# Cross-attention followed by a softmax-gated expert feed-forward over four batches

A Trainium2 kernel in raw Bass, and a series of changes to it. Each change is traced through the code, then its result is given.

For each of four batches, TensorE projects context and normalised input with operands split into a high part (`high` on ScalarE) and a low remainder (`low` on VectorE), and the sync queue stores the resulting q, k and v parts to DRAM. Attention then runs over sixteen units of four heads: score tiles in `psS`, exponentials on ScalarE, value products in `psO`, and row maxima prepared ahead in `psM` or `psE`. A router and nine experts follow, with most of the first batch's router stages interleaved into the last attention unit. Every engine has its own instruction stream, and counting semaphores alone order the engines. Some semaphores start with increments from the gpsimd block, which mark buffers as free at the outset.

## The inputs

The reference program's inputs, by name, type and shape:

~~~text
x: float32 [4, 512, 256]
ctx_1024: float32 [4, 1024, 256]
g_xattn: float32 [1]
g_ffn: float32 [1]
L0_xattn_Wq: float32 [256, 256]
L0_xattn_bq: float32 [256]
L0_xattn_Wk: float32 [256, 256]
L0_xattn_bk: float32 [256]
L0_xattn_Wv: float32 [256, 256]
L0_xattn_bv: float32 [256]
L0_xattn_Wo: float32 [256, 256]
L0_xattn_bo: float32 [256]
L0_ffn_gate_w: float32 [256, 8]
L0_ffn_gate_b: float32 [8]
L0_ffn_sw1: float32 [1, 256, 512]
L0_ffn_sb1: float32 [1, 512]
L0_ffn_sw2: float32 [1, 256, 256]
L0_ffn_sb2: float32 [1, 256]
L0_ffn_rw1: float32 [8, 256, 512]
L0_ffn_rb1: float32 [8, 512]
L0_ffn_rw2: float32 [8, 256, 256]
L0_ffn_rb2: float32 [8, 256]
~~~

## The kernel

This version passes the check below. Parts that the changes do not touch are left out, as marked.

~~~python
import math
from contextlib import ExitStack
import concourse.bass as bass
from concourse import mybir
F32 = mybir.dt.float32
F32R = mybir.dt.float32r
BF16 = mybir.dt.bfloat16
ALU = mybir.AluOpType
ACT = mybir.ActivationFunctionType
X_AXIS = mybir.AxisListType.X
P = 128
NB, NQ, NK, D = 4, 512, 1024, 256
NH, DH = 16, 16
DT = D // P
QT = NQ // P
KT = NK // P
HG = 4
NG = NH // HG
UNITS = NB * NG
TERMS = ((0, 0), (0, 1), (1, 0), (1, 1), (0, 2), (2, 0))
SROWS = len(TERMS) * DH
MROWS = SROWS + 3
VW = 32
NE = 9
NR = NE - 1
FF = 256
EARLY = 3
WCOLS = DT * 2 * FF + DT * D
BLK = 512
EPS = 1e-5
SCALE = 1.0 / DH ** 0.5
def build(nc, x, ctx_in, gates, wqkv, bqkv, wo, bo, gate_w, gate_b, wexp, b1, b2, ident, tri, out):
    dram = lambda name, shape, dt: nc.dram_tensor(name, shape, dt, kind="Internal").ap()
# ... lines 34 to 38 left out
    with ExitStack() as es:
        sb = lambda name, shape, dt=F32, st=es: st.enter_context(nc.sbuf_tensor(name, shape, dt))
        ps = lambda name, shape, st=es: st.enter_context(nc.psum_tensor(name, shape, F32))
        sem = lambda name: es.enter_context(nc.semaphore(name))
# ... lines 43 to 52 left out
        bq_s = sb("bq_s", [P, 3, DT])
        gb_s = sb("gb_s", [NR, 1])
        gw_raw = sb("gw_raw", [P, DT, NR])
        gwH = sb("gwH", [P, DT, NR], F32R)
        gwL = sb("gwL", [P, DT, NR], F32R)
        blank = sb("blank", [P, 1])
        none = sb("none", [HG * QT, 1])
        stats = sb("stats", [P, QT, 6])
        mv = sb("mv", [P, QT, 2])
        veps = sb("veps", [P, QT])
        std = sb("std", [P, QT])
        rstd = sb("rstd", [P, QT])
        nt = sb("nt", [P, QT])
        sa = ExitStack()
        a_names = [("parts", [P, 3, DT, 3, BLK], BF16), ("vst", [P, 4, 2, NH, VW], F32), ("kf", [P, 2, BLK], F32),
                   ("wA_raw", [P, 3, DT, D], F32), ("ctxt", [P, 2, DT, BLK], F32), ("zA", [P, QT, D], F32),
                   ("wAH", [P, 3, DT, D], F32R), ("wAL", [P, 3, DT, D], F32R), ("tH", [P, 3, DT, BLK], F32R),
                   ("tL", [P, 3, DT, BLK], F32R)]
        parts, vst, kf, wA_raw, ctxt, zA, wAH, wAL, tH, tL = (sb(*a, sa) for a in a_names)
        sa.close()
        nbytes = lambda shape, dt: (2 if dt == BF16 else 4) * math.prod(shape[1:])
        z_names = [("zTH", [P, 2, DT, BLK], F32R), ("zTL", [P, 2, DT, BLK], F32R), ("a_in", [P, QT, D], F32),
                   ("aT", [P, DT, BLK], F32), ("wo_s", [P, DT, D], F32), ("bo_s", [P, D], F32),
# ... lines 76 to 155 left out
        def w1(e, part):
            return (eW1H, eW1L)[part][:, e] if e < EARLY else (lW1H, lW1L)[part][:, e - EARLY]
        def w2(e, part):
            return (eW2H, eW2L)[part][:, e] if e < EARLY else (lW2H, lW2L)[part][:, e - EARLY]
        def cw_of(b):
            return cwT[:, bass.ds(b % 2, 1)].rearrange("e a t -> e (a t)")
        TILES = HG * QT
        FIRST = 12
        REST = TILES - FIRST
        AHEAD = TILES + FIRST
        MAX_TURN = 2
        MAX_COPY = 3
        LEAD = 2
        EARLY_PLACES = [(NB - 2, 1, place) for place in ("v1", "v3", "f0", "f1")]
        EARLY_PLACES += [(NB - 2, 2, place) for place in ("f0", "f1")]
        EARLY_PLACES += [(NB - 1, c, place) for c in range(2) for place in ("v1", "v2", "v3", "f0", "f1")]
        def early_tiles(b, c, place):
            if not isinstance(b, int):
                return []
            return [i for i, where in enumerate(EARLY_PLACES) if where == (b, c, place)]
        def max_tiles(u, step):
            for j in (2 * step, 2 * step + 1):
                yield (j, 1, FIRST + j) if j < REST else (j, 2, j - REST)
        def exists(last, u):
            return not last or u < NG
        block = es.enter_context(nc.Block())
        @block.sync
        def _(sp):
            sp.dma_start(ctxt[:, 0], ctx_in[0, :, 0:BLK].rearrange("(k p) t -> p k t", p=P)).then_inc(ctx_ld[0], 16)
            sp.dma_start(idn[:], ident).then_inc(idn_in, 16)
            sp.dma_start(wA_raw[:, 1:3], wqkv[:, 1:3]).then_inc(wkv_in, 16)
            sp.dma_start(ctxt[:, 1], ctx_in[0, :, BLK:2 * BLK].rearrange("(k p) t -> p k t", p=P)).then_inc(ctx_ld[1], 16)
            sp.dma_start(wA_raw[:, 0], wqkv[:, 0]).then_inc(wq_in, 16)
            sp.dma_start(xs[:, 0:QT, :], x[0].rearrange("(t p) d -> p t d", p=P)).then_inc(x0_in, 16)
            sp.dma_start(tg_in[:], gates).then_inc(consts, 16)
            sp.dma_start(bq_s[:], bqkv).then_inc(consts, 16)
            sp.dma_start(gw_raw[:], gate_w).then_inc(consts, 16)
            sp.dma_start(gb_s[:], gate_b).then_inc(consts, 16)
            sp.dma_start(trimask[:], tri).then_inc(consts, 16)
            for b in range(1, NB):
                sp.dma_start(xs[:, b * QT:(b + 1) * QT, :],
                             x[b].rearrange("(t p) d -> p t d", p=P)).then_inc(x_in, 16)
            def stores(b, load_next, before_last=None):
                if load_next:
                    for h in range(2):
                        sp.wait_ge(t_split, 6 * b + 2 * h + 2)
                        sp.dma_start(ctxt[:, h], ctx_in[b + 1, :, h * BLK:(h + 1) * BLK].rearrange(
                            "(k p) t -> p k t", p=P)).then_inc(ctx_ld[h], 16)
                for c in range(3):
                    if c == 2 and before_last:
                        before_last()
                    if c < 2:
                        for s in range(2):
                            slot = 2 * c + s
                            sp.wait_ge(v_taken, 2 + 4 * b + slot + 1)
                            sp.dma_start(v_pad[b, 2 * slot:2 * slot + 2].rearrange("t p c -> p t c"),
                                         vst[:, slot].rearrange("p t h v -> p t (h v)")).then_inc(v_st[slot], 16)
                    for m in range(DT):
                        sp.wait_ge(k_ok, 2 + 6 * b + 2 * c + m + 1)
                        dst = q_parts[b] if c == 2 else k_parts[b, :, :, c * BLK:(c + 1) * BLK]
                        sp.dma_start(dst[:, m * P:(m + 1) * P, :].rearrange("s p t -> p s t"),
                                     parts[:, c, m]).then_inc(qk_st[c], 16)
            def load_unit(b, u):
                for t, (qp, kp) in enumerate(TERMS):
                    rows = slice(t * DH, (t + 1) * DH)
                    heads = slice(u * HG * DH, (u + 1) * HG * DH)
                    sp.dma_start(qst[rows, u], q_parts[b, qp, heads, :].rearrange("(h d) t -> d h t", d=DH)
                                 ).then_inc(unit_ld[u], 16)
                    sp.dma_start(kst[rows, u], k_parts[b, kp, heads, :].rearrange("(h d) t -> d h t", d=DH)
                                 ).then_inc(unit_ld[u], 16)
            def load_values(b, u):
                sp.dma_start(vt[:, u], v_pad[b, :, :, u * HG * VW:(u + 1) * HG * VW].rearrange("k p c -> p k c")
                             ).then_inc(v_ld[u], 16)
            def load_max(b, u):
                for s in range(3):
                    sp.dma_start(qst[SROWS + s:SROWS + s + 1, u], msb[:, u % 2, s, :]).then_inc(m_ld[u], 16)
            def first_unit():
                for c in range(3):
                    sp.wait_ge(qk_st[c], 32 + 32)
                load_unit(0, 0)
# ... lines 236 to 240 left out
            def first_max():
                sp.wait_ge(mt_split, 1)
                load_max(0, 0)
            stores(NB - 1, False)
            first_max()
            sp.wait_ge(f_full, 6 + 6 * NB)
            for s in range(4):
                sp.wait_ge(v_st[s], 16 + 16)
# ... lines 249 to 258 left out
            def unit_dmas(b, u, last):
                if exists(last, u + 1):
                    sp.wait_ge(mt_split, 4 * b + u + 2)
                    load_max(b, (u + 1) % NG)
                if not last:
                    sp.wait_ge(pv_done, 4 + KT * (4 * b + u + 1))
                    load_unit(b + 1, u)
                    load_values(b + 1, u)
                sp.wait_ge(o_taken, 4 * b + u + 2)
                sp.dma_start(attn[b, :, :, u * HG * DH:(u + 1) * HG * DH], ast[:, u % 2]).then_inc(a_st[u % 2], 16)
# ... lines 269 to 271 left out
            for s in range(2):
                sp.wait_ge(a_st[s], 16 + 16 * (UNITS - NG) // 2)
            sp.dma_start(a_in[:], attn[0]).then_inc(a_ld, 16)
            sp.dma_start(wo_s[:], wo).then_inc(c_in, 16)
            sp.dma_start(bo_s[:], bo).then_inc(c_in, 16)
            sp.dma_start(b1_s[:], b1).then_inc(c_in, 16)
            sp.dma_start(b2_s[:], b2).then_inc(c_in, 16)
            for u in range(NG):
                unit_dmas(NB - 1, u, True)
            for s in range(2):
                sp.wait_ge(a_st[s], 16 + 16 * UNITS // 2)
            def store_weights(b):
                sp.wait_ge(cwt_ok, b + 1)
                cols = bass.ds(b * BLK, BLK)
                sp.dma_start(cw_rows[:, cols], cw_of(b)[0:NR]).then_inc(cw_st, 16)
            def broadcast_weights(b, e):
                sp.wait_ge(g_ok, 2 + 18 * b + (2 * (e - 1) if e > 2 else 0))
                row = cw_rows[e - 1:e, bass.ds(b * BLK, BLK)]
                sp.dma_start(cwb[:, e % 2, :], row.to_broadcast([P, BLK])).then_inc(cwb_ld[e % 2], 16)
            def expert_dmas(b, last):
                for e in range(3, NE):
# ... lines 293 to 304 left out
            store_weights(0)
            sp.wait_ge(ot_full, UNITS)
            sp.wait_ge(cw_st, 16)
            for e in (1, 2):
                broadcast_weights(0, e)
            with sp.Fori(0, NB - 1) as b:
                expert_dmas(b, False)
            expert_dmas(NB - 1, True)
            sp.wait_ge(out_st, 16 + 16 * NB)
            sp.wait_ge(a_ld, 16 * (NB + 1))
        @block.gpsimd
        def _(pool):
            for s, n in ((f_full, 6), (f_taken, 2), (k_ok, 2), (v_taken, 2), (m_free, 2), (e_done, 2),
                         (pv_done, 4), (o_taken, 1), (g_ok, 2), (w2_done, 2), (y_taken, 1), (out_st, 16)):
                pool.sem_inc(s, n)
            for c in range(3):
                pool.sem_inc(qk_st[c], 32)
            for s in range(4):
                pool.sem_inc(v_st[s], 16)
# ... lines 324 to 330 left out
            pool.wait_ge(pads, 1)
            nc.gpsimd.memset(kst[SROWS:MROWS], 1.0).then_inc(ones_k, 1)
            pool.wait_ge(ones_k, 1)
            def split_max(n, parity):
# ... lines 335 to 343 left out
            def third_parts(b):
                for c in range(3):
                    for m in range(DT):
                        pool.wait_ge(r_ok, 6 * b + 2 * c + m + 1)
                        nc.gpsimd.tensor_tensor(parts[:, c, m, 2], kf[:, m], parts[:, c, m, 1],
                                                ALU.subtract).then_inc(k_ok, 1)
            pool.wait_ge(z_ok, 1)
            nc.gpsimd.dma_start(wraw[:, 0], wexp[0]).then_inc(raw_ld[0], 16)
            nc.gpsimd.dma_start(wraw[:, 1], wexp[1]).then_inc(raw_ld[1], 16)
# ... lines 353 to 357 left out
            for s in range(4):
                pool.wait_ge(v_st[s], 16 + 16 * NB)
            pool.wait_ge(f_full, 6 + 6 * NB)
            nc.gpsimd.memset(cwT[:], 1.0).then_inc(cw_ones, 1)
            pool.wait_ge(cw_ones, 1)
            def prepare(e, r, outs):
                nw1 = DT * 2 * FF
# ... lines 365 to 374 left out
            def flat(tensors, e):
                return tuple(t[:, bass.ds(e, 1)].rearrange("p a k c -> p (a k c)") for t in tensors)
# ... lines 377 to 386 left out
            for u in range(NG - 1):
                split_max(4 * (NB - 1) + u + 1, (u + 1) % 2)
            pool.wait_ge(ot_full, UNITS)
            for s in range(2):
                pool.wait_ge(a_st[s], 16 + 16 * UNITS // 2)
            for e in range(EARLY, NE):
                r = e % 2
# ... lines 394 to 398 left out
        def _(act):
            def sqrt_of(n):
                act.wait_ge(var_ok, n)
                nc.scalar.activation(std[:], veps[:], ACT.Sqrt).then_inc(std_ok, 1)
            def weights_high(part):
                nc.scalar.copy(wAH[:, part].rearrange("p a k c -> p (a k c)"),
                               wA_raw[:, part].rearrange("p a k c -> p (a k c)")).then_inc(wA_hi, 1)
            act.wait_ge(wkv_in, 16)
            weights_high(slice(1, 3))
            def high(b, c):
                act.wait_ge(f_full, 6 * b + 2 * c + 2)
                if c < 2:
                    act.wait_ge(ctx_ld[c], 16 * (b + 1))
                for k in range(DT):
                    if c == 2:
                        act.wait_ge(t_full, 2 * b + k + 1)
                    nc.scalar.copy(tH[:, c, k], psT[:, k] if c == 2 else ctxt[:, c, k]).then_inc(t_hi, 1)
            def biased(b, c):
                for m in range(DT):
                    i = 6 * b + 2 * c + m
                    act.wait_ge(f_full, 6 + i + 1)
                    act.wait_ge(k_ok, i + 1)
                    act.wait_ge(qk_st[c], 32 * (b + 1))
                    bias = bq_s[:, 0 if c == 2 else 1, m:m + 1]
                    nc.scalar.activation(kf[:, m], psF[:, m], ACT.Identity, bias=bias)
                    nc.scalar.activation(parts[:, c, m, 0], psF[:, m], ACT.Identity,
                                         bias=bias).then_inc(f_taken, 1)
            def values(b, c):
                for s in range(2):
                    slot = 2 * c + s
                    act.wait_ge(v_full, 4 * b + slot + 1)
                    act.wait_ge(v_st[slot], 16 * (b + 1))
                    nc.scalar.copy(vst[:, slot, :, :, 0:DH], psV[:, s].rearrange("p t (h d) -> p t h d", d=DH)
                                   ).then_inc(v_taken, 1)
            def phase_a(b, last):
                values(b, 0)
                biased(b, 0)
                high(b, 2)
                if not last:
                    sqrt_of(b + 2)
                values(b, 1)
                biased(b, 1)
                if not last:
                    high(b + 1, 0)
                biased(b, 2)
                if not last:
                    high(b + 1, 1)
            def copy_max(n, parity):
                act.wait_ge(mt_full, n + 1)
                nc.scalar.copy(mcp[:], psO[0:TILES, parity, 0:P]).then_inc(mt_copied, 1)
            high(0, 0)
            high(0, 1)
# ... lines 451 to 459 left out
            copy_max(0, 0)
            nc.scalar.activation(tg[:], tg_in[:], ACT.Tanh).then_inc(tanh_ok, 1)
            def exponentials(s, slot, j):
                if j == 0:
                    act.wait_ge(pv_done, s + 1)
                act.wait_ge(s_full, 4 * s + j + 1)
                nc.scalar.activation(pr[:, slot, j], psS[:, j % 2], ACT.Exp, scale=SCALE).then_inc(e_done, 1)
            for s in range(LEAD):
                for j in range(HG):
                    exponentials(s, s % 4, j)
            def unit_exps(b, u, last):
                n = 4 * b + u
                for k in range(KT):
                    ahead = exists(last, u + (k + LEAD) // KT)
                    for j in range(HG):
                        if ahead:
                            exponentials(8 * n + k + LEAD, (k + LEAD) % 4, j)
                        if k == MAX_COPY and j == 0 and exists(last, u + 1):
                            act.wait_ge(mt_split, n + 1)
                            copy_max(n + 1, (u + 1) % 2)
                        if k == KT - 1 and j == 1:
                            act.wait_ge(pv_done, 4 + KT * (n + 1))
                            nc.scalar.copy(osb[:], psO[:, u % 2]).then_inc(o_copied, 1)
                    if last and u == NG - 1 and k in router and k < KT - 1:
                        router[k](0)
            def r_attn(b):
                act.wait_ge(at_full, b + 1)
                for k in range(DT):
                    nc.scalar.activation(aT[:, k], psX[:, k], ACT.Identity,
                                         bias=bq_s[:, 2, k:k + 1]).then_inc(at_ok, 1)
            def r_sqrt(b):
                sqrt_of(NB + 1 + b)
            def r_high(b):
                act.wait_ge(zt_full, b + 1)
                for k in range(DT):
                    nc.scalar.copy(zTH[:, bass.ds(b % 2, 1), k].rearrange("p a c -> p (a c)"), psX[:, k]).then_inc(zt_hi, 1)
            def r_logits(b):
                act.wait_ge(lg_full, b + 1)
                nc.scalar.activation(lT[:], psX[0:NR, 0], ACT.Identity, bias=gb_s[:, 0:1]).then_inc(lg_sb, 1)
            def r_exp(b):
                act.wait_ge(d_ok, b + 1)
                nc.scalar.activation(pt[:, 1], pt[:, 0], ACT.Exp).then_inc(ex_ok, 1)
            def r_cwt(b):
                act.wait_ge(cwt_full, b + 1)
                nc.scalar.copy(cw_of(b)[0:NR], psX[0:NR, 0]).then_inc(cwt_ok, 1)
            router = {0: r_attn, 2: r_sqrt, 3: r_high, 4: r_logits, 5: r_exp, 7: r_cwt}
            with act.Fori(0, NB - 1) as b:
                for u in range(NG):
                    unit_exps(b, u, False)
            for u in range(NG):
                if u == NG - 1:
                    act.wait_ge(c_in, 16 * 4)
                    act.wait_ge(cw_ones, 1)
                unit_exps(NB - 1, u, True)
            def silu(b, e, j):
                act.wait_ge(h_full, 18 * b + 2 * e + j + 1)
                nc.scalar.activation(sil[:, j], psH[:, j, 0], ACT.Silu, bias=b1_s[:, e, j:j + 1]).then_inc(sil_ok, 1)
            def gated_high(b, e, j):
                if j == 0:
                    act.wait_ge(w2_done, 9 * b + (e + 1 if e else 2))
                act.wait_ge(g_ok, 2 + 18 * b + 2 * e + j + 1)
                nc.scalar.copy(gH[:, e % 2, j], g[:, j]).then_inc(gh_ok, 1)
            def sum_copy(b):
                act.wait_ge(w2_done, 2 + 9 * (b + 1))
                for m in range(DT):
                    nc.scalar.copy(yT[:, m], psY[:, m]).then_inc(y_copied, 1)
            for s in range(2):
                act.wait_ge(a_st[s], 16 + 16 * UNITS // 2)
            for j in range(2):
                silu(0, 0, j)
                gated_high(0, 0, j)
                if j == 0:
                    r_cwt(0)
            def experts(b, last):
                for e in range(1, NE):
                    for j in range(2):
                        silu(b, e, j)
                        gated_high(b, e, j)
                    if not last and e - 1 in router:
# ... lines 539 to 550 left out
        def _(dve):
            V = nc.vector
            def chain(ins, value):
                ins.then_inc(dchain, 1)
                dve.wait_ge(dchain, value)
            NORM1, NORM2 = 3, 7
            def variances(rows, base):
                V.memset(blank[:], 0.0)
                for t in range(QT):
                    last = V.bn_stats(stats[:, t], rows(t))
                chain(last, base + 1)
                V.memset(blank[:], 0.0)
                for t in range(QT):
                    last = V.bn_aggr(mv[:, t], stats[:, t])
                chain(last, base + 2)
                V.tensor_scalar(veps[:], mv[:, :, 1], EPS, None, ALU.add).then_inc(var_ok, 1)
            def normalise(rows, dst, done, nth, base):
                dve.wait_ge(std_ok, nth)
# ... lines 569 to 576 left out
                last.then_inc(done, 1)
            def x_rows(b):
                return lambda t: xs[:, bass.ds(b * QT + t, 1)].rearrange("p a d -> p (a d)")
            def low(b, c):
                for k in range(DT):
                    dve.wait_ge(t_hi, 6 * b + 2 * c + k + 1)
                    V.tensor_tensor(tL[:, c, k], psT[:, k] if c == 2 else ctxt[:, c, k], tH[:, c, k].bitcast(F32),
                                    ALU.subtract).then_inc(t_split, 1)
            def early_tile(i):
                dve.wait_ge(m_full, i + 1)
                V.tensor_reduce(mneg[:, 0, i:i + 1], psE, X_AXIS, ALU.max, negate=True).then_inc(m_free, 1)
            def early(b, c, place):
                for i in early_tiles(b, c, place):
                    early_tile(i)
            def second_parts(b, c, base):
                for t in range(QT):
                    early(b, c, f"v{t}")
                for m in range(DT):
                    early(b, c, f"f{m}")
                    dve.wait_ge(f_taken, 2 + 6 * b + 2 * c + m + 1)
                    chain(V.tensor_tensor(kf[:, m], kf[:, m], parts[:, c, m, 0], ALU.subtract), base + m + 1)
                    V.tensor_copy(parts[:, c, m, 1], kf[:, m]).then_inc(r_ok, 1)
            def weights_low(nth, part):
                dve.wait_ge(wA_hi, nth)
                V.tensor_tensor(wAL[:, part].rearrange("p a k c -> p (a k c)"),
                                wA_raw[:, part].rearrange("p a k c -> p (a k c)"),
                                wAH[:, part].bitcast(F32).rearrange("p a k c -> p (a k c)"),
                                ALU.subtract).then_inc(wA_ok, 1)
# ... lines 605 to 611 left out
            A_LINKS = 2 + 5 + 6
            def phase_a(b, last):
                base = b * A_LINKS + 7
                second_parts(b, 0, base)
                low(b, 2)
                if not last:
                    dve.wait_ge(x_in, 16 * (NB - 1))
                    variances(x_rows(b + 1), base + 2)
                    second_parts(b, 1, base + 4)
                    low(b + 1, 0)
                    normalise(x_rows(b + 1), zA, z_ok, b + 2, base + 6)
                    second_parts(b, 2, base + 11)
                    low(b + 1, 1)
                else:
                    second_parts(b, 1, base + 2)
                    second_parts(b, 2, base + 4)
# ... lines 628 to 633 left out
            chain(V.tensor_copy(gwH[:], gw_raw[:]), A0 + 1)
            V.tensor_tensor(gwL[:], gw_raw[:], gwH[:].bitcast(F32), ALU.subtract).then_inc(gw_ok, 1)
            B0 = A0 + 1
            def reduce_tile(t, parity, i):
                dve.wait_ge(m_full, t + 1)
                V.tensor_reduce(mneg[:, parity, i:i + 1], psM[:, i % 2], X_AXIS, ALU.max,
                                negate=True).then_inc(m_free, 1)
            for i in range(FIRST):
                reduce_tile(TILES + i, 1, i)
            B1 = B0
            U_LINKS = 1
            def unit(b, u, last):
                n = 4 * b + u
                links = B1 + U_LINKS * n
                for k in range(KT):
                    for j, off, i in max_tiles(u, k):
                        if exists(last, u + off):
                            reduce_tile(AHEAD + TILES * n + j, (u + off) % 2, i)
                    if last and u == NG - 1 and k in router:
                        f, before = router[k]
                        f(0, links + before)
                dve.wait_ge(ot_full, n + 1)
                dve.wait_ge(o_taken, n + 1)
                o = psO[:, u % 2].rearrange("p (h v) -> p h v", v=VW)
                used = U_LINKS if exists(last, u + 1) else RL + 1
                chain(V.reciprocal(rden[:], o[:, :, DH]), links + used)
                dve.wait_ge(a_st[u % 2], 16 * (2 * b + u // 2 + 1))
                V.tensor_tensor(ast[:, u % 2].rearrange("p t (h d) -> p (t h) d", d=DH), o[:, :, 0:DH],
                                rden[:].unsqueeze(2).to_broadcast([P, QT * HG, DH]), ALU.mult).then_inc(o_taken, 1)
            def r_residual(b, base):
                if not isinstance(b, int):
# ... lines 665 to 673 left out
            def r_norm(b, base):
                normalise(x_rows(b), z2, z2_ok, NB + 1 + b, base)
            def r_low(b, base):
                for k in range(DT):
                    dve.wait_ge(zt_hi, 2 * b + k + 1)
                    V.tensor_tensor(zTL[:, bass.ds(b % 2, 1), k].rearrange("p a c -> p (a c)"), psX[:, k],
                                    zTH[:, bass.ds(b % 2, 1), k].bitcast(F32).rearrange("p a c -> p (a c)"),
                                    ALU.subtract).then_inc(zt_ok, 1)
            def r_shift(b, base):
                dve.wait_ge(lt_full, b + 1)
                lg = psX[:, 1, 0:QT * NR].rearrange("p (t e) -> p t e", e=NR)
                chain(V.tensor_reduce(small[:, 0], lg, X_AXIS, ALU.max, negate=True), base + 1)
                V.tensor_tensor(pt[:, 0], lg, small[:, 0].unsqueeze(2).to_broadcast([P, QT, NR]),
                                ALU.add).then_inc(d_ok, 1)
# ... lines 688 to 709 left out
            router = {1: (r_residual, 0), 2: (r_norm, 4), 3: (r_low, 9), 5: (r_shift, 9), 6: (r_choose, 10)}
            RL = 17
            with dve.Fori(0, NB - 1) as b:
                for u in range(NG):
                    unit(b, u, False)
            for u in range(NG):
                if u == NG - 1:
                    dve.wait_ge(c_in, 16 * 4)
                    dve.wait_ge(tanh_ok, 1)
                    dve.wait_ge(cw_ones, 1)
                unit(NB - 1, u, True)
            C1 = B1 + U_LINKS * (UNITS - 1) + RL + 1
            E_LINKS = 2 * NR + RL
            def gate(b, e, j, value):
                dve.wait_ge(sil_ok, 18 * b + 2 * e + j + 1)
                if e:
# ... lines 726 to 732 left out
            def gated_low(b, e, j):
                dve.wait_ge(gh_ok, 18 * b + 2 * e + j + 1)
                V.tensor_tensor(gL[:, e % 2, j], g[:, j], gH[:, e % 2, j].bitcast(F32),
                                ALU.subtract).then_inc(gl_ok, 1)
            for s in range(2):
                dve.wait_ge(a_st[s], 16 + 16 * UNITS // 2)
            gate(0, 0, 0, 0)
            gate(0, 0, 1, 0)
# ... lines 741 to 766 left out
            with dve.Fori(0, NB - 1) as b:
                experts(b, False)
            experts(NB - 1, True)
        @block.tensor
        def _(pe):
            mm, tr = nc.tensor.matmul, nc.tensor.transpose
            pe.wait_ge(idn_in, 16)
            def turn(b):
                pe.wait_ge(z_ok, b + 1)
                for k in range(DT):
                    for t in range(QT):
                        last = tr(psT[:, k, t * P:(t + 1) * P], zA[:, t, k * P:(k + 1) * P], idn[:])
                    last.then_inc(t_full, 1)
            def turn_max(n, parity, tiles, first=False):
                pe.wait_ge(m_free, 2 + tiles)
                if not first:
                    pe.wait_ge(o_taken, n)
                tr(psO[0:TILES, parity, 0:P], mneg[:, parity], idn[:]).then_inc(mt_full, 1)
            def early(b, c, place):
                for i in early_tiles(b, c, place):
                    if i == 0:
                        pe.wait_ge(unit_ld[0], 16 * 12)
                    else:
                        pe.wait_ge(m_free, 2 + i)
                    h, qt = divmod(i, QT)
                    for half in range(2):
                        last = mm(psE[:, half * BLK:(half + 1) * BLK],
                                  qst[0:SROWS, 0, h, qt * P:(qt + 1) * P],
                                  kst[0:SROWS, 0, h, half * BLK:(half + 1) * BLK], start=True, stop=True)
                    last.then_inc(m_full, 1)
            def project(b, c):
                pe.wait_ge(t_split, 6 * b + 2 * c + 2)
                terms = ((wAH, tH), (wAL, tH), (wAH, tL))
                if c < 2:
                    for t in range(QT):
                        if t % 2 == 0:
                            pe.wait_ge(v_taken, 4 * b + 2 * c + t // 2 + 1)
                        for i, (wt, tt) in enumerate(terms):
                            for k in range(DT):
                                last = mm(psV[:, t // 2, t % 2], tt[:, c, k, t * P:(t + 1) * P], wt[:, 2, k],
                                          start=(i == 0 and k == 0), stop=(i == 2 and k == DT - 1))
                        if t % 2:
                            last.then_inc(v_full, 1)
                        early(b, c, f"v{t}")
                w = 0 if c == 2 else 1
                if c == 2:
                    pe.wait_ge(wA_ok, 2)
                for m in range(DT):
                    pe.wait_ge(f_taken, 6 * b + 2 * c + m + 1)
                    for i, (wt, tt) in enumerate(terms):
                        for k in range(DT):
                            last = mm(psF[:, m], wt[:, w, k, m * P:(m + 1) * P], tt[:, c, k],
                                      start=(i == 0 and k == 0), stop=(i == 2 and k == DT - 1))
                    last.then_inc(f_full, 1)
                    early(b, c, f"f{m}")
                    if m == 0 and c == 2 and isinstance(b, int) and b == NB - 1:
                        turn_max(0, 0, TILES, first=True)
            def phase_a(b, last):
                project(b, 0)
                turn(b)
                project(b, 1)
                project(b, 2)
            pe.wait_ge(wA_ok, 1)
            with pe.Fori(0, NB - 2) as b:
                phase_a(b, False)
            phase_a(NB - 2, False)
            phase_a(NB - 1, True)
            def max_tile(t, slot, i):
                h, qt = divmod(i, QT)
                pe.wait_ge(m_free, t + 1)
                for half in range(2):
                    last = mm(psM[:, i % 2, half * BLK:(half + 1) * BLK],
                              qst[0:SROWS, slot, h, qt * P:(qt + 1) * P],
                              kst[0:SROWS, slot, h, half * BLK:(half + 1) * BLK], start=True, stop=True)
                last.then_inc(m_full, 1)
            def score_tile(s, slot, kt, j):
                pe.wait_ge(e_done, 4 * s + j + 1)
                mm(psS[:, j % 2], kst[:, slot, j, kt * P:(kt + 1) * P], qst[:, slot, j], start=True,
                   stop=True).then_inc(s_full, 1)
            pe.wait_ge(f_taken, 2 + 6 * NB)
            pe.wait_ge(v_taken, 2 + 4 * NB)
            pe.wait_ge(ones_k, 1)
            pe.wait_ge(unit_ld[1], 16 * 12)
            BEFORE = 5
# ... lines 851 to 858 left out
            def values(b, u, k):
                n = 4 * b + u
                if k == 0:
                    pe.wait_ge(mt_copied, n + 1)
                    pe.wait_ge(v_ld[u], 16 * (b + 1))
                pe.wait_ge(e_done, 2 + 4 * (8 * n + k + 1))
                for j in range(HG):
                    last = mm(psO[j * VW:(j + 1) * VW, u % 2], vt[:, u, k, j * VW:(j + 1) * VW], pr[:, k % 4, j],
                              start=(k == 0), stop=(k == KT - 1), skip_group_check=True)
                last.then_inc(pv_done, 1)
            def unit(b, u, last):
                n = 4 * b + u
                for k in range(KT):
                    nxt, kt = divmod(k + LEAD, KT)
                    slot = (u + nxt) % NG
                    ahead = exists(last, u + nxt)
                    tiles = [(j, off, i) for j, off, i in max_tiles(u, k) if exists(last, u + off)]
                    if ahead and kt == 0:
                        pe.wait_ge(m_ld[slot], 48 * (b + 1 + (u + 1) // NG))
                    def score(j):
                        if ahead:
                            score_tile(8 * n + k + LEAD, slot, kt, j)
                    score(0)
                    score(1)
                    values(b, u, k)
                    score(2)
                    score(3)
                    for j, off, i in tiles:
                        if off == 2 and i == 0:
                            pe.wait_ge(unit_ld[(u + 2) % NG], 16 * 12 * (b + 1 + (u + 2) // NG))
                        max_tile(AHEAD + TILES * n + j, (u + off) % NG, i)
                    if k == MAX_TURN and exists(last, u + 1):
                        turn_max(n + 1, (u + 1) % 2, AHEAD + TILES * n + REST)
                    if last and u == NG - 1 and k in during_attention:
                        during_attention[k](0)
                pe.wait_ge(o_copied, n + 1)
                for t in range(QT):
                    fin = tr(psO[:, u % 2, t * P:(t + 1) * P], osb[:, t * P:(t + 1) * P], idn[:])
                fin.then_inc(ot_full, 1)
            def r_attn(b):
                pe.wait_ge(a_ld, 16 * (b + 1))
                if not isinstance(b, int):
                    pe.wait_ge(cwt_ok, b)
                for k in range(DT):
                    for t in range(QT):
                        last = tr(psX[:, k, t * P:(t + 1) * P], a_in[:, t, k * P:(k + 1) * P], idn[:])
                last.then_inc(at_full, 1)
            def r_wo(b):
                pe.wait_ge(at_ok, 2 * b + 2)
                for t in range(QT):
                    for k in range(DT):
                        last = mm(psX[:, t // 2, (t % 2) * D:(t % 2 + 1) * D], aT[:, k, t * P:(t + 1) * P], wo_s[:, k],
                                  start=(k == 0), stop=(k == DT - 1))
                last.then_inc(wo_full, 1)
            def r_turn(b):
                pe.wait_ge(z2_ok, b + 1)
                for k in range(DT):
                    for t in range(QT):
                        last = tr(psX[:, k, t * P:(t + 1) * P], z2[:, t, k * P:(k + 1) * P], idn[:])
                last.then_inc(zt_full, 1)
            def zt(part, b, k):
                return (zTH, zTL)[part][:, bass.ds(b % 2, 1), k].rearrange("p a c -> p (a c)")
            def r_logits(b):
                pe.wait_ge(zt_ok, 2 * b + 2)
                for i, (wt, part) in enumerate(((gwH, 0), (gwL, 0), (gwH, 1))):
                    for k in range(DT):
                        last = mm(psX[0:NR, 0], wt[:, k], zt(part, b, k), start=(i == 0 and k == 0),
                                  stop=(i == 2 and k == DT - 1))
                last.then_inc(lg_full, 1)
            def r_lturn(b):
                pe.wait_ge(lg_sb, b + 1)
                for t in range(QT):
                    last = mm(psX[:, 1, t * NR:(t + 1) * NR], lT[:, t * P:(t + 1) * P], idn[0:NR, 0:NR],
                              start=True, stop=True)
                last.then_inc(lt_full, 1)
            def r_cturn(b):
                pe.wait_ge(cw_ok, b + 1)
                for t in range(QT):
                    last = tr(psX[0:NR, 0, t * P:(t + 1) * P], pt[:, 3, t], idn[:])
                last.then_inc(cwt_full, 1)
            router = {0: r_attn, 1: r_wo, 3: r_turn, 4: r_logits, 5: r_lturn, 7: r_cturn}
            during_attention = {k: router[k] for k in router if k < 7}
            with pe.Fori(0, NB - 1) as b:
                for u in range(NG):
                    unit(b, u, False)
            for u in range(NG):
                if u == NG - 1:
                    pe.wait_ge(c_in, 16 * 4)
                    pe.wait_ge(gw_ok, 1)
                    pe.wait_ge(m_free, 2 + UNITS * TILES)
                unit(NB - 1, u, True)
            def second(b, e, k, stop=False):
                pe.wait_ge(gl_ok, 18 * b + 2 * e + k + 1)
                if e == 0 and k == 0:
                    pe.wait_ge(y_taken, b + 1)
                for m in range(DT):
# ... lines 955 to 959 left out
            def first(b, e, j):
                pe.wait_ge(g_ok, 18 * b + 2 * e + j + 1)
                for ab in range(2):
                    m = 2 * ab + j
                    for i, (wp, zp) in enumerate(((0, 0), (1, 0), (0, 1))):
                        for k in range(DT):
                            last = mm(psH[:, j, ab], w1(e, wp)[:, k, m * P:(m + 1) * P], zt(zp, b, k),
                                      start=(i == 0 and k == 0), stop=(i == 2 and k == DT - 1))
                last.then_inc(h_full, 1)
            def turn_sum(b):
                pe.wait_ge(y_copied, 2 * b + 2)
                for t in range(QT):
                    for m in range(DT):
                        last = tr(psY[:, t // 2, (t % 2) * D + m * P:(t % 2) * D + (m + 1) * P],
                                  yT[:, m, t * P:(t + 1) * P], idn[:])
                last.then_inc(yt_full, 1)
# ... lines 976 to 992 left out
                if not last:
                    first(b + 1, 0, 1)
                turn_sum(b)
            pe.wait_ge(w_ok, 1)
            pe.wait_ge(zt_ok, 2)
            first(0, 0, 0)
            r_cturn(0)
            first(0, 0, 1)
            pe.wait_ge(o_taken, UNITS + 1)
            with pe.Fori(0, NB - 1) as b:
                experts(b, False)
            experts(NB - 1, True)
def kernel(x, ctx_1024, g_xattn, g_ffn, L0_xattn_Wq, L0_xattn_bq, L0_xattn_Wk, L0_xattn_bk, L0_xattn_Wv,
           L0_xattn_bv, L0_xattn_Wo, L0_xattn_bo, L0_ffn_gate_w, L0_ffn_gate_b, L0_ffn_sw1, L0_ffn_sb1,
# ... lines 1007 to 1010 left out
    def rows(w):
        w = np.asarray(w)
        return w.reshape(w.shape[0] // P, P, w.shape[1]).transpose(1, 0, 2)
    def spread(v, n=P):
        return np.broadcast_to(np.asarray(v), (n, np.asarray(v).shape[0]))
    w1 = np.concatenate([np.asarray(L0_ffn_sw1), np.asarray(L0_ffn_rw1)])
    w2 = np.concatenate([np.asarray(L0_ffn_sw2), np.asarray(L0_ffn_rw2)])
    b1 = np.concatenate([np.asarray(L0_ffn_sb1), np.asarray(L0_ffn_rb1)])
    arrays = {
        "x": x, "ctx": np.asarray(ctx_1024).transpose(0, 2, 1),
        "gates": spread(np.concatenate([np.asarray(g_xattn), np.asarray(g_ffn)])),
        "wqkv": np.stack([rows(np.asarray(w).T) for w in (L0_xattn_Wq, L0_xattn_Wk, L0_xattn_Wv)], axis=1),
        "bqkv": np.stack([np.asarray(v).reshape(DT, P).T for v in (L0_xattn_bq, L0_xattn_bk, L0_xattn_bv)], axis=1),
        "wo": rows(np.asarray(L0_xattn_Wo).T), "bo": spread(L0_xattn_bo),
        "gate_w": rows(L0_ffn_gate_w), "gate_b": np.asarray(L0_ffn_gate_b).reshape(NR, 1),
        "wexp": np.stack([np.concatenate([rows(a).reshape(P, -1), rows(c).reshape(P, -1)], axis=1)
                          for a, c in zip(w1, w2)]),
# ... lines 1028 to 1034 left out
    args = [nc.dram_tensor(k, v.shape, mybir.dt.from_np(v.dtype), kind="ExternalInput").ap()
            for k, v in arrays.items()]
    out = nc.dram_tensor("out", (NB, NQ, D), F32, kind="ExternalOutput").ap()
# ... lines 1038 to 1041 left out
~~~

## The check

Each version is built for the chip and then run in the instruction-level simulator with its race detector on. The run must end, and the outputs must be finite and agree with the reference within bounds. A version can fail by a data race (a PSUM bank conflict among them), a semaphore race, a deadlock, NaN or inf, wrong values, a read of memory that it has not written, or a refusal by the build. The simulator fills memory that was never written with NaN and refuses most reads of bytes that still belong to an earlier tile.

## Change 1, to the kernel above

~~~diff
--- before.py
+++ after.py
@@ -198,7 +198,7 @@
             def stores(b, load_next, before_last=None):
                 if load_next:
                     for h in range(2):
-                        sp.wait_ge(t_split, 6 * b + 2 * h + 2)
+                        sp.wait_ge(t_split, 2 + 6 * b + 2 * h + 2)
                         sp.dma_start(ctxt[:, h], ctx_in[b + 1, :, h * BLK:(h + 1) * BLK].rearrange(
                             "(k p) t -> p k t", p=P)).then_inc(ctx_ld[h], 16)
                 for c in range(3):
@@ -314,7 +314,7 @@
             sp.wait_ge(a_ld, 16 * (NB + 1))
         @block.gpsimd
         def _(pool):
-            for s, n in ((f_full, 6), (f_taken, 2), (k_ok, 2), (v_taken, 2), (m_free, 2), (e_done, 2),
+            for s, n in ((f_full, 6), (t_split, 2), (f_taken, 2), (k_ok, 2), (v_taken, 2), (m_free, 2), (e_done, 2),
                          (pv_done, 4), (o_taken, 1), (g_ok, 2), (w2_done, 2), (y_taken, 1), (out_st, 16)):
                 pool.sem_inc(s, n)
             for c in range(3):
@@ -774,6 +774,7 @@
             def turn(b):
                 pe.wait_ge(z_ok, b + 1)
                 for k in range(DT):
+                    pe.wait_ge(t_split, 6 * b + k + 1)
                     for t in range(QT):
                         last = tr(psT[:, k, t * P:(t + 1) * P], zA[:, t, k * P:(k + 1) * P], idn[:])
                     last.then_inc(t_full, 1)
@@ -795,7 +796,7 @@
                                   kst[0:SROWS, 0, h, half * BLK:(half + 1) * BLK], start=True, stop=True)
                     last.then_inc(m_full, 1)
             def project(b, c):
-                pe.wait_ge(t_split, 6 * b + 2 * c + 2)
+                pe.wait_ge(t_split, 2 + 6 * b + 2 * c + 2)
                 terms = ((wAH, tH), (wAL, tH), (wAH, tL))
                 if c < 2:
                     for t in range(QT):
~~~

The change starts t_split at two in the gpsimd block, raises its thresholds in stores and project by two, and makes turn wait on it before each half of psT is rewritten. Two things are to be checked: whether turn's threshold 6 * b + k + 1 implies that low(b - 1, 2) has read psT[:, k], and whether every wait on t_split counts the two initial increments.

`low` adds two to t_split per input, and VectorE's phase_a runs low(b, 2) ahead of low(b + 1, 0). With Pool's two counted, half k of low(b - 1, 2) brings the count to 2 + 6 * (b - 1) + 4 + k + 1 = 6 * b + k + 1, which is turn's threshold. Each `low` waits on t_hi, so `high` has read psT[:, k] as well.

All three thresholds carry the two, so Pool's two must also come before VectorE's. Pool's loop issues f_full's six first, then t_split's two. high(0, 0) and high(0, 1) wait only on f_full and ctx_ld, and their `low` calls only on t_hi, so four VectorE increments can precede Pool's two.

In stores at b = 0, h = 0, t_split >= 4 is met by Pool's two plus low(0, 0), or by low(0, 0) plus low(0, 1). project(0, 0), behind wA_ok, has the same ambiguity. Both groups contain low(0, 0), so on a chip ctxt[:, 0] is free either way; the check's rule against a semaphore race is still broken.

Verdict: it fails with a semaphore race.

Result: the version failed with a semaphore race.

~~~text
SemaphoreRace: SP (I-67) waits for semaphore $123 t_split >= 4, which can be met by Pool (I-638) (incremented it to 2), DVE (I-2477) (incremented it to 3), DVE (I-2479) (incremented it to 4) and also by DVE (I-2477) (incremented it to 3), DVE (I-2479) (incremented it to 4), DVE (I-2481) (incremented it to 5), DVE (I-2483) (incremented it to 6): on hardware the wait may pass after either.
~~~

## Change 2, to the kernel above

~~~diff
--- before.py
+++ after.py
@@ -198,7 +198,7 @@
             def stores(b, load_next, before_last=None):
                 if load_next:
                     for h in range(2):
-                        sp.wait_ge(t_split, 6 * b + 2 * h + 2)
+                        sp.wait_ge(t_split, 2 + 6 * b + 2 * h + 2)
                         sp.dma_start(ctxt[:, h], ctx_in[b + 1, :, h * BLK:(h + 1) * BLK].rearrange(
                             "(k p) t -> p k t", p=P)).then_inc(ctx_ld[h], 16)
                 for c in range(3):
~~~

The change raises by two the t_split count for which stores waits before it loads each half of the next batch's ctxt. Two things are to be checked: whether t_split can reach 6 * b + 2 * h + 4 without any DMA that the sync queue issues after that wait, and whether that count implies that high and low have finished reading ctxt[:, h].

The thresholds in stores are now 6 * b + 4 for h = 0 and 6 * b + 6 for h = 1, the last increments of low(b, 1) and low(b, 2). low(b, 1) uses the ctxt[:, 1] loaded by the opening DMAs or by stores(b - 1). low(b, 2) follows high(b, 2), which reads what turn(b) wrote after project(b, 0). On ScalarE, high(b, 2) stands behind values(b, 0) and biased(b, 0). Their waits `act.wait_ge(v_st[slot], 16 * (b + 1))` and `act.wait_ge(qk_st[c], 32 * (b + 1))` count Pool's initial 16 and 32, so they need no DMA later than those of stores(b - 1). high(b + 1, 0), the first reader of the new context, comes later on ScalarE. The count is therefore reached from work already issued.

t_split counts `low` from zero here. low(b, 0) ends at 6 * b + 2 and low(b, 1) at 6 * b + 4, so each threshold lies two past the reader of its half. Each half of `low` first waits for the matching t_hi, so the copy in `high` is finished too, and the DMA overwrites a ctxt[:, h] with no reader left.

Verdict: it passes the check.

Result: the version passed the check.

## Change 3, to the kernel above

~~~diff
--- before.py
+++ after.py
@@ -65,7 +65,7 @@
         nt = sb("nt", [P, QT])
         sa = ExitStack()
         a_names = [("parts", [P, 3, DT, 3, BLK], BF16), ("vst", [P, 4, 2, NH, VW], F32), ("kf", [P, 2, BLK], F32),
-                   ("wA_raw", [P, 3, DT, D], F32), ("ctxt", [P, 2, DT, BLK], F32), ("zA", [P, QT, D], F32),
+                   ("wA_raw", [P, 3, DT, D], F32), ("ctxt", [P, 2, QT, D], F32), ("zA", [P, QT, D], F32),
                    ("wAH", [P, 3, DT, D], F32R), ("wAL", [P, 3, DT, D], F32R), ("tH", [P, 3, DT, BLK], F32R),
                    ("tL", [P, 3, DT, BLK], F32R)]
         parts, vst, kf, wA_raw, ctxt, zA, wAH, wAL, tH, tL = (sb(*a, sa) for a in a_names)
@@ -181,10 +181,10 @@
         block = es.enter_context(nc.Block())
         @block.sync
         def _(sp):
-            sp.dma_start(ctxt[:, 0], ctx_in[0, :, 0:BLK].rearrange("(k p) t -> p k t", p=P)).then_inc(ctx_ld[0], 16)
+            sp.dma_start(ctxt[:, 0], ctx_in[0, 0:BLK].rearrange("(t p) d -> p t d", p=P)).then_inc(ctx_ld[0], 16)
             sp.dma_start(idn[:], ident).then_inc(idn_in, 16)
             sp.dma_start(wA_raw[:, 1:3], wqkv[:, 1:3]).then_inc(wkv_in, 16)
-            sp.dma_start(ctxt[:, 1], ctx_in[0, :, BLK:2 * BLK].rearrange("(k p) t -> p k t", p=P)).then_inc(ctx_ld[1], 16)
+            sp.dma_start(ctxt[:, 1], ctx_in[0, BLK:2 * BLK].rearrange("(t p) d -> p t d", p=P)).then_inc(ctx_ld[1], 16)
             sp.dma_start(wA_raw[:, 0], wqkv[:, 0]).then_inc(wq_in, 16)
             sp.dma_start(xs[:, 0:QT, :], x[0].rearrange("(t p) d -> p t d", p=P)).then_inc(x0_in, 16)
             sp.dma_start(tg_in[:], gates).then_inc(consts, 16)
@@ -198,9 +198,9 @@
             def stores(b, load_next, before_last=None):
                 if load_next:
                     for h in range(2):
-                        sp.wait_ge(t_split, 6 * b + 2 * h + 2)
-                        sp.dma_start(ctxt[:, h], ctx_in[b + 1, :, h * BLK:(h + 1) * BLK].rearrange(
-                            "(k p) t -> p k t", p=P)).then_inc(ctx_ld[h], 16)
+                        sp.wait_ge(t_full, 6 * b + 2 * h + 2)
+                        sp.dma_start(ctxt[:, h], ctx_in[b + 1, h * BLK:(h + 1) * BLK].rearrange(
+                            "(t p) d -> p t d", p=P)).then_inc(ctx_ld[h], 16)
                 for c in range(3):
                     if c == 2 and before_last:
                         before_last()
@@ -314,7 +314,7 @@
             sp.wait_ge(a_ld, 16 * (NB + 1))
         @block.gpsimd
         def _(pool):
-            for s, n in ((f_full, 6), (f_taken, 2), (k_ok, 2), (v_taken, 2), (m_free, 2), (e_done, 2),
+            for s, n in ((f_full, 6), (t_split, 2), (f_taken, 2), (k_ok, 2), (v_taken, 2), (m_free, 2), (e_done, 2),
                          (pv_done, 4), (o_taken, 1), (g_ok, 2), (w2_done, 2), (y_taken, 1), (out_st, 16)):
                 pool.sem_inc(s, n)
             for c in range(3):
@@ -407,12 +407,9 @@
             weights_high(slice(1, 3))
             def high(b, c):
                 act.wait_ge(f_full, 6 * b + 2 * c + 2)
-                if c < 2:
-                    act.wait_ge(ctx_ld[c], 16 * (b + 1))
                 for k in range(DT):
-                    if c == 2:
-                        act.wait_ge(t_full, 2 * b + k + 1)
-                    nc.scalar.copy(tH[:, c, k], psT[:, k] if c == 2 else ctxt[:, c, k]).then_inc(t_hi, 1)
+                    act.wait_ge(t_full, 6 * b + 2 * c + k + 1)
+                    nc.scalar.copy(tH[:, c, k], psT[:, k]).then_inc(t_hi, 1)
             def biased(b, c):
                 for m in range(DT):
                     i = 6 * b + 2 * c + m
@@ -580,7 +577,7 @@
             def low(b, c):
                 for k in range(DT):
                     dve.wait_ge(t_hi, 6 * b + 2 * c + k + 1)
-                    V.tensor_tensor(tL[:, c, k], psT[:, k] if c == 2 else ctxt[:, c, k], tH[:, c, k].bitcast(F32),
+                    V.tensor_tensor(tL[:, c, k], psT[:, k], tH[:, c, k].bitcast(F32),
                                     ALU.subtract).then_inc(t_split, 1)
             def early_tile(i):
                 dve.wait_ge(m_full, i + 1)
@@ -771,11 +768,16 @@
         def _(pe):
             mm, tr = nc.tensor.matmul, nc.tensor.transpose
             pe.wait_ge(idn_in, 16)
-            def turn(b):
-                pe.wait_ge(z_ok, b + 1)
+            def turn(b, c):
+                src = zA if c == 2 else ctxt[:, c]
+                if c == 2:
+                    pe.wait_ge(z_ok, b + 1)
+                else:
+                    pe.wait_ge(ctx_ld[c], 16 * (b + 1))
                 for k in range(DT):
+                    pe.wait_ge(t_split, 6 * b + 2 * c + k + 1)
                     for t in range(QT):
-                        last = tr(psT[:, k, t * P:(t + 1) * P], zA[:, t, k * P:(k + 1) * P], idn[:])
+                        last = tr(psT[:, k, t * P:(t + 1) * P], src[:, t, k * P:(k + 1) * P], idn[:])
                     last.then_inc(t_full, 1)
             def turn_max(n, parity, tiles, first=False):
                 pe.wait_ge(m_free, 2 + tiles)
@@ -795,7 +797,7 @@
                                   kst[0:SROWS, 0, h, half * BLK:(half + 1) * BLK], start=True, stop=True)
                     last.then_inc(m_full, 1)
             def project(b, c):
-                pe.wait_ge(t_split, 6 * b + 2 * c + 2)
+                pe.wait_ge(t_split, 2 + 6 * b + 2 * c + 2)
                 terms = ((wAH, tH), (wAL, tH), (wAH, tL))
                 if c < 2:
                     for t in range(QT):
@@ -823,9 +825,15 @@
                         turn_max(0, 0, TILES, first=True)
             def phase_a(b, last):
                 project(b, 0)
-                turn(b)
+                turn(b, 2)
                 project(b, 1)
+                if not last:
+                    turn(b + 1, 0)
                 project(b, 2)
+                if not last:
+                    turn(b + 1, 1)
+            turn(0, 0)
+            turn(0, 1)
             pe.wait_ge(wA_ok, 1)
             with pe.Fori(0, NB - 2) as b:
                 phase_a(b, False)
@@ -1017,7 +1025,7 @@
     w2 = np.concatenate([np.asarray(L0_ffn_sw2), np.asarray(L0_ffn_rw2)])
     b1 = np.concatenate([np.asarray(L0_ffn_sb1), np.asarray(L0_ffn_rb1)])
     arrays = {
-        "x": x, "ctx": np.asarray(ctx_1024).transpose(0, 2, 1),
+        "x": x, "ctx": ctx_1024,
         "gates": spread(np.concatenate([np.asarray(g_xattn), np.asarray(g_ffn)])),
         "wqkv": np.stack([rows(np.asarray(w).T) for w in (L0_xattn_Wq, L0_xattn_Wk, L0_xattn_Wv)], axis=1),
         "bqkv": np.stack([np.asarray(v).reshape(DT, P).T for v in (L0_xattn_bq, L0_xattn_bk, L0_xattn_bv)], axis=1),
~~~

The change loads the context untransposed and transposes it on the tensor engine through psT, with t_full now counting all three inputs of a batch, as t_split does. Two things are to be checked: whether turn's t_split wait keeps each psT[:, k] intact until high and low have read it, and whether the order of turn, project, high and low across the engines lets every wait be met.

Each `low` adds two to t_split, which starts at two. Half k of the input before (b, c) brings the count to 2 + (6 * b + 2 * c - 2) + k + 1 = 6 * b + 2 * c + k + 1, exactly turn's threshold. That `low` waited on t_hi, so both readers of psT[:, k] are done. turn(0, 0) waits for 1 and 2; every VectorE increment lies behind t_hi and t_full, so Pool's two come first and meet both.

TensorE runs turn(0, 0) and turn(0, 1), then per batch project(b, 0), turn(b, 2), project(b, 1), turn(b + 1, 0), project(b, 2), turn(b + 1, 1). turn(b, 2) needs low(b, 1), which for b > 0 is behind biased(b - 1, 2). turn(b + 1, 0) needs low(b, 2), behind biased(b, 0). turn(b + 1, 1) needs low(b + 1, 0), behind biased(b, 1). The project and turn feeding each one stand earlier on TensorE.

Loads also fit: stores waits for t_full >= 6 * b + 2 * h + 2, the end of turn(b, h), which now reads ctxt[:, h] in place of `high` and `low`.

Verdict: it passes the check.

Result: the version passed the check.

## Change 4, on top of change 3

~~~diff
--- before.py
+++ after.py
@@ -797,7 +797,7 @@
                                   kst[0:SROWS, 0, h, half * BLK:(half + 1) * BLK], start=True, stop=True)
                     last.then_inc(m_full, 1)
             def project(b, c):
-                pe.wait_ge(t_split, 2 + 6 * b + 2 * c + 2)
+                pe.wait_ge(t_split, 6 * b + 2 * c + 2)
                 terms = ((wAH, tH), (wAL, tH), (wAH, tL))
                 if c < 2:
                     for t in range(QT):
~~~

The change lowers project's t_split threshold by two, while the gpsimd block's two initial increments of t_split stay. Two things are to be checked: whether the t_split waits in the turn calls ahead of project(b, 0) and project(b, 1) imply that low has written tL[:, c], and whether project(NB - 1, 2), with no turn(b + 1, 0) ahead of it, is ordered after low(NB - 1, 2).

t_split reaches 2 + 6 * b + 2 * c + 2 when low(b, c) ends. Ahead of project(b, 0) stands turn(b, 1), whose k = 1 wait is for 6 * b + 4, the end of low(b, 0). Ahead of project(b, 1) stands turn(b, 2), whose last wait is for 6 * b + 6, the end of low(b, 1). For b < 3, ahead of project(b, 2) stands turn(b + 1, 0), whose last wait is for 6 * b + 8, the end of low(b, 2). Those waits already cover what project reads in tL[:, c].

For b = 3, project(3, 2) itself waits for 24 = 2 + 18 + 4, which is only low(3, 1). Its predecessor project(3, 1) carries early tiles: EARLY_PLACES gives (3, 1, "v1") to (3, 1, "f1") the indices 11 to 15. Tile 15 waits `pe.wait_ge(m_free, 2 + i)`, that is 17, or two initial plus fifteen reductions, so early_tile(14) is done. VectorE runs that in second_parts(3, 1), after low(3, 2).

The Trainium skill's PSUM page states that VectorE's queue is strict FIFO. Its VectorE page warns that a read directly behind a write on that engine can be stale, and that a semaphore or one intervening operation removes this. Here early_tile(11) to early_tile(14) follow low(3, 2), each behind m_full for a tile that TensorE starts after the previous reduction. tL[:, 2] is therefore written before project(3, 2) starts.

Verdict: it passes the check.

Result: the version passed the check.

## Change 5, to the kernel above

~~~diff
--- before.py
+++ after.py
@@ -56,6 +56,7 @@
         gwH = sb("gwH", [P, DT, NR], F32R)
         gwL = sb("gwL", [P, DT, NR], F32R)
         blank = sb("blank", [P, 1])
+        warm = sb("warm", [P, 1])
         none = sb("none", [HG * QT, 1])
         stats = sb("stats", [P, QT, 6])
         mv = sb("mv", [P, QT, 2])
@@ -173,6 +174,15 @@
             if not isinstance(b, int):
                 return []
             return [i for i, where in enumerate(EARLY_PLACES) if where == (b, c, place)]
+        TAIL = KT * (UNITS - 2) + 2 + LEAD
+        ROUTER_AT = KT * (NG - 2) + 3
+        def score_bank(s, j):
+            if isinstance(s, int) and s >= TAIL and j >= 2:
+                return psM[:, 1, (j - 2) * NQ:(j - 1) * NQ]
+            return psS[:, j % 2]
+        def router_stage(u, k, last):
+            stage = KT * u + k - ROUTER_AT
+            return stage if last and 0 <= stage < KT else None
         def max_tiles(u, step):
             for j in (2 * step, 2 * step + 1):
                 yield (j, 1, FIRST + j) if j < REST else (j, 2, j - REST)
@@ -463,7 +473,7 @@
                 if j == 0:
                     act.wait_ge(pv_done, s + 1)
                 act.wait_ge(s_full, 4 * s + j + 1)
-                nc.scalar.activation(pr[:, slot, j], psS[:, j % 2], ACT.Exp, scale=SCALE).then_inc(e_done, 1)
+                nc.scalar.activation(pr[:, slot, j], score_bank(s, j), ACT.Exp, scale=SCALE).then_inc(e_done, 1)
             for s in range(LEAD):
                 for j in range(HG):
                     exponentials(s, s % 4, j)
@@ -480,8 +490,12 @@
                         if k == KT - 1 and j == 1:
                             act.wait_ge(pv_done, 4 + KT * (n + 1))
                             nc.scalar.copy(osb[:], psO[:, u % 2]).then_inc(o_copied, 1)
-                    if last and u == NG - 1 and k in router and k < KT - 1:
-                        router[k](0)
+                    stage = router_stage(u, k, last)
+                    if stage == 0:
+                        act.wait_ge(c_in, 16 * 4)
+                        act.wait_ge(cw_ones, 1)
+                    if stage in router:
+                        router[stage](0)
             def r_attn(b):
                 act.wait_ge(at_full, b + 1)
                 for k in range(DT):
@@ -713,10 +727,6 @@
                 for u in range(NG):
                     unit(b, u, False)
             for u in range(NG):
-                if u == NG - 1:
-                    dve.wait_ge(c_in, 16 * 4)
-                    dve.wait_ge(tanh_ok, 1)
-                    dve.wait_ge(cw_ones, 1)
                 unit(NB - 1, u, True)
             C1 = B1 + U_LINKS * (UNITS - 1) + RL + 1
             E_LINKS = 2 * NR + RL
@@ -840,8 +850,15 @@
                               kst[0:SROWS, slot, h, half * BLK:(half + 1) * BLK], start=True, stop=True)
                 last.then_inc(m_full, 1)
             def score_tile(s, slot, kt, j):
-                pe.wait_ge(e_done, 4 * s + j + 1)
-                mm(psS[:, j % 2], kst[:, slot, j, kt * P:(kt + 1) * P], qst[:, slot, j], start=True,
+                if isinstance(s, int) and s >= TAIL:
+                    if s == TAIL:
+                        pe.wait_ge(e_done, 4 * s + j % 2 + 1)
+                        pe.wait_ge(m_free, 2 + UNITS * TILES)
+                    else:
+                        pe.wait_ge(e_done, 2 + 4 * (s - 1) + j + 1)
+                else:
+                    pe.wait_ge(e_done, 4 * s + j + 1)
+                mm(score_bank(s, j), kst[:, slot, j, kt * P:(kt + 1) * P], qst[:, slot, j], start=True,
                    stop=True).then_inc(s_full, 1)
             pe.wait_ge(f_taken, 2 + 6 * NB)
             pe.wait_ge(v_taken, 2 + 4 * NB)
@@ -889,8 +906,13 @@
                         max_tile(AHEAD + TILES * n + j, (u + off) % NG, i)
                     if k == MAX_TURN and exists(last, u + 1):
                         turn_max(n + 1, (u + 1) % 2, AHEAD + TILES * n + REST)
-                    if last and u == NG - 1 and k in during_attention:
-                        during_attention[k](0)
+                    stage = router_stage(u, k, last)
+                    if stage == 0:
+                        pe.wait_ge(c_in, 16 * 4)
+                        pe.wait_ge(gw_ok, 1)
+                        pe.wait_ge(m_free, 2 + UNITS * TILES)
+                    if stage in router:
+                        router[stage](0)
                 pe.wait_ge(o_copied, n + 1)
                 for t in range(QT):
                     fin = tr(psO[:, u % 2, t * P:(t + 1) * P], osb[:, t * P:(t + 1) * P], idn[:])
@@ -937,7 +959,6 @@
                     last = tr(psX[0:NR, 0, t * P:(t + 1) * P], pt[:, 3, t], idn[:])
                 last.then_inc(cwt_full, 1)
             router = {0: r_attn, 1: r_wo, 3: r_turn, 4: r_logits, 5: r_lturn, 7: r_cturn}
-            during_attention = {k: router[k] for k in router if k < 7}
             with pe.Fori(0, NB - 1) as b:
                 for u in range(NG):
                     unit(b, u, False)
~~~

The change moves the first batch's router stages on ScalarE and TensorE to an earlier step, puts some late score tiles in psM, and drops three VectorE waits. Two things are to be checked: whether the steps at which VectorE's unit runs its router stages let the waits of the other two engines be met, and whether r_cturn(0) and r_cwt(0) each run exactly once.

With KT = 8 and NG = 4, `ROUTER_AT = KT * (NG - 2) + 3` is 19, so stages 0 to 4 fall in u = 2, k = 3 to 7, and stages 5 to 7 in u = 3, k = 0 to 2. ScalarE and TensorE follow that. VectorE's unit keeps `if last and u == NG - 1 and k in router`, so its r_norm runs at u = 3, k = 2.

In u = 2, TensorE reaches stage 3 at k = 6, and r_turn(0) waits for z2_ok >= 1. r_norm supplies that, but VectorE must first finish unit(3, 2), which after its steps waits in `dve.wait_ge(ot_full, n + 1)` with n = 14. The fifteenth ot_full increment comes from TensorE's transposes at the end of the same unit, behind r_turn(0). The circle is closed. ScalarE stops one step earlier, in r_sqrt(0) on var_ok, which VectorE's `variances` increments.

Stage 7 of both routers is now called inside the units, while the later calls `r_cturn(0)` and `r_cwt(0)` remain, so each would run twice. Stage 7 lies in u = 3 of the last batch, which TensorE and ScalarE never enter, so the circle is met first.

Verdict: it deadlocks.

Result: the version deadlocked.

~~~text
DeadlockException: Deadlock detected!
simulate(): machine quiescent with 41 timeline(s) still parked — deadlock:
  core 0 I-2098: parked on SemWait { wait: SyncWait { sync_type: semaphore, id: 118, ant_name: Some("var_ok"), wait_mode: sem_ge_imm, wait_value: Some(5), wait_reg: None }, receive_overhead_ns: 8 }
  core 0 I-2100: parked on DeviceAcquire { device: Engine { engine: Activation, component: WAIT_STAGE }, role: OTHER, parts: DeviceParts { mask: 65535, mode: 0 } }
  core 0 I-3239: parked on SemWait { wait: SyncWait { sync_type: semaphore, id: 159, ant_name: Some("ot_full"), wait_mode: sem_ge_imm, wait_value: Some(15), wait_reg: None }, receive_overhead_ns: 11 }
[cut]
~~~
